# A change to a kernel

A Trainium2 kernel in raw Bass. Each change is traced through the code before it is run; then its result is given, and at the end why.

## The inputs

From the reference program:

~~~python
kernel_name = 'mk_seq_postln_d1_jaxref_r8_45ca34'
_drawn_inputs = setup_inputs
def setup_inputs(seed: int=0):
    np.random.seed(seed)
    _w = jnp.asarray
    def _L0_attn_setup():
        import jax, jax.numpy as jnp
        import numpy as np
        D_MODEL = 128
        NUM_HEADS = 16
        D_HEAD = D_MODEL // NUM_HEADS
        LAMBDA_INIT = 0.8
        EPS = 1e-05
        B, N = (4, 128)
        key = jax.random.key(seed)
        ks = jax.random.split(key, 10)
        w_scale = 1.0 / np.sqrt(D_MODEL)
        d2 = 2 * D_HEAD * NUM_HEADS
        return {'X': jax.random.normal(ks[0], (B, N, D_MODEL), jnp.float32), 'Wq': jax.random.normal(ks[1], (d2, D_MODEL), jnp.float32) * w_scale, 'Wk': jax.random.normal(ks[2], (d2, D_MODEL), jnp.float32) * w_scale, 'Wv': jax.random.normal(ks[3], (d2, D_MODEL), jnp.float32) * w_scale, 'Wo': jax.random.normal(ks[4], (D_MODEL, d2), jnp.float32) * w_scale, 'lq1': jax.random.normal(ks[5], (NUM_HEADS, D_HEAD), jnp.float32), 'lk1': jax.random.normal(ks[6], (NUM_HEADS, D_HEAD), jnp.float32), 'lq2': jax.random.normal(ks[7], (NUM_HEADS, D_HEAD), jnp.float32), 'lk2': jax.random.normal(ks[8], (NUM_HEADS, D_HEAD), jnp.float32), 'rms_scale': jnp.ones((2 * D_HEAD,), jnp.float32)}
    _L0_attn_in = _L0_attn_setup()
    def _L0_ffn_setup():
        import jax, jax.numpy as jnp
        import numpy as np
        key = jax.random.key(seed)
        k0, k1, k2, k3 = jax.random.split(key, 4)
        B, S, D, F, E = (8, 256, 128, 256, 8)
        x = jax.random.normal(k0, (B, S, D), dtype=jnp.float32)
        Wg = jax.random.normal(k1, (D, E), dtype=jnp.float32) * 0.02
        W1 = jax.random.normal(k2, (E, D, F), dtype=jnp.float32) * 0.02
        W2 = jax.random.normal(k3, (E, F, D), dtype=jnp.float32) * 0.02
        return {'x': x, 'Wg': Wg, 'W1': W1, 'W2': W2}
    _L0_ffn_in = _L0_ffn_setup()
    _d = {'L0_attn_X': _L0_attn_in['X'], 'L0_attn_Wq': _L0_attn_in['Wq'], 'L0_attn_Wk': _L0_attn_in['Wk'], 'L0_attn_Wv': _L0_attn_in['Wv'], 'L0_attn_Wo': _L0_attn_in['Wo'], 'L0_attn_lq1': _L0_attn_in['lq1'], 'L0_attn_lk1': _L0_attn_in['lk1'], 'L0_attn_lq2': _L0_attn_in['lq2'], 'L0_attn_lk2': _L0_attn_in['lk2'], 'L0_attn_rms_scale': _L0_attn_in['rms_scale'], 'L0_ffn_Wg': _L0_ffn_in['Wg'], 'L0_ffn_W1': _L0_ffn_in['W1'], 'L0_ffn_W2': _L0_ffn_in['W2']}
    _x0 = _d['L0_attn_X']
    _d['L0_attn_X'] = jax.random.normal(jax.random.fold_in(jax.random.key(seed), 1), (2, 1024, 128), dtype=_x0.dtype)
    del _x0
    return _d
def setup_inputs(seed=0):
    import zlib
    import numpy as np
    out = dict(_drawn_inputs(seed))
    spreads = {'L0_attn_rms_scale': (1.0, 0.2)}
    factors = {'L0_ffn_Wg': 8.0, 'L0_ffn_W1': 8.0, 'L0_ffn_W2': 8.0}
    for name, (base, spread) in spreads.items():
        noise = np.random.default_rng([zlib.crc32(name.encode()), seed]).standard_normal(out[name].shape)
        drawn = base * np.exp(spread * noise) if base else spread * noise
        out[name] = jnp.asarray(drawn.astype(out[name].dtype))
    for name, factor in factors.items():
        out[name] = (out[name] * factor).astype(out[name].dtype)
    return out
~~~

## The kernel

This version passes the check below. Parts that the changes do not touch are left out, as marked.

~~~python
from contextlib import ExitStack
import concourse.bass as bass
from concourse import mybir
ALU = mybir.AluOpType
ACT = mybir.ActivationFunctionType
AX = mybir.AxisListType
F32 = mybir.dt.float32
BF16 = mybir.dt.bfloat16
I32 = mybir.dt.int32
B, N, D = 2, 1024, 128
H, DH = 16, 8
E, F = 8, 256
T = B * N
CAP = T // E
LAMBDA_INIT, EPS = 0.8, 1e-5
SCALE = float(DH) ** -0.5
P = 128
BANK = 512
NT = N // P
TT = T // P
MAPS = 4
GB = 2 * H // MAPS
G = B * GB
ROWS = 9 * DH
SROWS = ROWS + 2
NBUF = 3
NRING = 4
NRING_B = 3
NSLOT = 6
COLS = 4
MAX_TILES = [7, 6, 4, 5, 0, 3, 1, 2]
FIRST_TILES = [3, 0, 1, 2, 7, 6, 4, 5]
SHIFT_LAG = 6
PIECE = 256
LEAD, LAG = 0.3, 0.26
FAR = 1 << 40
MAP_ORDER = (0, 2, 1, 3)
def taken(c0, c1):
    if c1 - c0 == MAPS:
        return slice(0, MAPS), [(c, c) for c in MAP_ORDER]
    if c1 - c0 == 2:
        return slice(c0 // 2, MAPS, 2), [(c0 // 2 + 2 * k, k) for k in range(2)]
    return slice(MAP_ORDER[c0], MAP_ORDER[c0] + 1), [(MAP_ORDER[c0], 0)]
def mirrored(c):
    return c // 2 == 1
def spans(lo, hi):
    out = []
    while lo < hi:
        end = min(hi, (lo // BANK + 1) * BANK)
        out.append((lo, end))
        lo = end
    return out
LOAD_INC = 6 * 16
N_SMALL = P // (2 * DH) + 9
N_QK = B * 2 * 2 * 2
N_FIRST_QK = 4
N_EARLY_QK = 5
N_PROJ = N_QK + TT
PROJ_BANKS = 4
PROJ_FIRST = 9
PROJ_EVERY = 2
PROJ_ORDER = list(range(PROJ_FIRST)) + [i + d for i in range(PROJ_FIRST, N_QK) for d in (0, N_QK - PROJ_FIRST)] + list(range(2 * N_QK - PROJ_FIRST, N_PROJ))
STORED = [range(N_FIRST_QK), range(N_FIRST_QK, 6), range(6, 11), range(11, N_QK)]
SLOT_STORES = {1: 1, 2: 2, 4: 3}
WARM = 9
N_BITS = 30
SEARCH = N_BITS // 2
QUADS = TT // 4
HALF_Q = QUADS // B
N_HID = E * 2 * QUADS
Y_SOON = 3
Y_BLOCKS = [(4 * q, 4 * q + 4) for q in range(QUADS - 1)] + [(TT - 4, TT - 1), (TT - 1, TT)]
Y_UNITS = [(j, e) for j in range(len(Y_BLOCKS)) for e in range(E)]
Y_BANKS = [3, 4, 0, 5, 6, 7]
def max_units(tiles):
    out = []
    for i in tiles:
        for n, (a, z) in enumerate(spans(0, P * (i + 1))):
            maps = max(1, 1 << (BANK // (z - a)).bit_length() - 1)
            out += [(i, n, c, c + min(maps, MAPS), a, z) for c in range(0, MAPS, min(maps, MAPS))]
    return out
def holds_diagonal(unit):
    return unit[-1] > P * unit[0]
TILES = [(0, s) for s in range(NT // 2)] + [(1, s) for s in range(NT)]
NTILE = len(TILES)
def tile_span(j):
    half, s = TILES[j]
    return max(P * s, BANK * half), BANK * (half + 1)
def masked(j):
    return tile_span(j)[0] == P * TILES[j][1]
def tile_of(unit):
    return TILES.index((unit[3] // BANK, unit[0]))
def score_units(j):
    a, z = tile_span(j)
    maps = min(MAPS, max(1, 1 << (BANK // (z - a)).bit_length() - 1))
    return [(TILES[j][1], c, c + maps, a, z) for c in range(0, MAPS, maps)]
def pieces(j):
    a, z = tile_span(j)
    step_by = PIECE if TILES[j][1] else BANK
    return [(lo, min(lo + step_by, z)) for lo in range(a, z, step_by)]
def width(unit):
    return (unit[-1] - unit[-2]) * (unit[-3] - unit[-4])
MAX_ITEMS = [max_units(MAX_TILES if g else FIRST_TILES) for g in range(G)]
N_SCORE = [len(score_units(j)) for j in range(NTILE)]
def plan():
# ... lines 106 to 109 left out
    for g in range(G):
        at = 0
        for unit in MAX_ITEMS[g]:
            streams["a"].append((g - 1 - LEAD + at / total, "max", g, unit))
            at += width(unit) + 62
    rows = [i for i, x in enumerate(streams["a"]) if x[3] == MAX_ITEMS[x[2]][-1]]
    for g in reversed(range(G)):
        at = min(rows[g] + 1 + (SHIFT_LAG if g else 1), len(streams["a"]))
# ... lines 118 to 120 left out
    for g in range(G):
        at = 0
        for j in range(NTILE):
            mine = score_units(j)
            for k, unit in enumerate(mine):
                streams["b"].append((g + (at + sizes[j] * k / len(mine)) / total, "score", g, unit))
            cut = pieces(j)
            for k, span in enumerate(cut):
                streams["p"].append((g + LAG + (at + sizes[j] * k / len(cut)) / total, "product", g, (j, span)))
            at += sizes[j]
# ... lines 131 to 141 left out
    def dense_step():
        nonlocal dve
        name, q = steps.pop(0)
        dve = max(dve, now + fill) + {"heads": 1300, "project": 2150, "x1": 650, "logits": 250}[name]
        dense_at[name, q] = dve + 100
        if (name, q) == ("project", HALF_Q - 1):
            dve += 2500
            for k in range(HALF_Q):
                dve += 1250
                dense_at["normal", k] = dve + 100
    def dense_ready():
        name, q = steps[0]
        if name == "heads":
            return dense_at.get(("heads", q - 1) if q else ("begin", 0), FAR)
        if name == "project":
            return max(dense_at["heads", q], dense_at["project", q - 1] if q else 0)
        return dense_at["normal" if name == "x1" else "x1", q]
# ... lines 159 to 173 left out
    def after_mask():
        nonlocal pool
        if stages and stages[0][0] <= pool:
            _, g, k = stages.pop(0)
            pool += (1060, 850, 735)[k]
            pool_order.append(("norm", g, k))
            if k < 2:
                stages.insert(0, (pool + 100, g, k + 1))
# ... lines 182 to 202 left out
    def flush_copies(start):
        nonlocal act
        while copies and copies[0][0] <= start:
            at, g, half = copies.pop(0)
            act = max(act, at) + 477
            act_order.append(("copy", g, half))
            copied[g, half] = act + 130
            if half:
                outs.extend([(act + 130 + wake, g, 0), (act + 130 + wake, g, 1)])
# ... lines 212 to 304 left out
PE_ORDER, DVE_ORDER, ACT_ORDER, POOL_ORDER = plan()
A_PLACE, A_LAST, B_THROUGH, B_OUT = {}, {}, {}, {}
# ... lines 307 to 329 left out
def build(nc, X, XT, WqT, WkT, WvT, WoT, lq1, lk1, lq2, lk2, rms, Wg, W1, W2, c_ident, c_causal, c_same, c_before,
          c_weight, c_step, c_causal2, c_ident2, c_keep, out):
    parts_dram = nc.dram_tensor("parts", (2, 3, G * MAPS * DH, N), BF16).ap()
    first_dram = nc.dram_tensor("first", (3, 2, 2, MAPS * DH, BANK), BF16).ap()
    ctx = ExitStack()
    with ctx:
        def sb(name, shape, dt=F32):
            return ctx.enter_context(nc.sbuf_tensor(name, shape, dt))
        def sem(name):
            return ctx.enter_context(nc.semaphore(name))
        x_tok = sb("x_tok", [P, TT, D])
        xT = sb("xT", [P, T])
# ... lines 342 to 352 left out
        before = sb("before", [P, P])
# ... lines 354 to 365 left out
        def operand(whole, first, g, rows, c, a, z):
            if g:
                return whole[g % NBUF][0:rows, c, a:z]
            at = (a // BANK * MAPS + c) * BANK
            return first[0:rows, at + a % BANK:at + a % BANK + z - a]
        p_at = NBUF * nq
        probs = [arena[:, p_at + k * nq // 2:p_at + (k + 1) * nq // 2].rearrange("p (c n) -> p c n", c=MAPS) for k in range(NSLOT)]
        group_sb = a_b[:, 2 * nq:2 * nq + 3 * BANK].rearrange("p (r n) -> p r n", r=3)
# ... lines 374 to 377 left out
        rest = sb("rest", [P, 2, BANK])
# ... lines 379 to 396 left out
        def m_part(r):
            return m_parts[:, r, :].rearrange("p (h z) -> p h z", z=3 * m_half)[:, :, 0:m_half]
# ... lines 399 to 435 left out
        bank = [ctx.enter_context(nc.psum_tensor(f"bank{i}", [P, BANK], F32)) for i in range(8)]
# ... lines 437 to 451 left out
        s_pool_const = sem("s_pool_const")
        s_proj = sem("s_proj")
        s_gproj = sem("s_gproj")
        s_hi = sem("s_hi")
        s_rest = sem("s_rest")
        s_mid = sem("s_mid")
        s_lo = sem("s_lo")
        s_block = sem("s_block")
        s_brest = sem("s_brest")
# ... lines 461 to 493 left out
        s_prob = sem("s_prob")
        s_prt = sem("s_prt")
        s_count = sem("s_count")
        s_total = sem("s_total")
        s_tie = sem("s_tie")
        s_tiesum = sem("s_tiesum")
        s_selt = sem("s_selt")
        s_sel = sem("s_sel")
        s_gate = sem("s_gate")
        s_hid = sem("s_hid")
        s_gelu = sem("s_gelu")
        s_y = sem("s_y")
        s_yacc = sem("s_yacc")
        s_var = sem("s_var")
        s_std = sem("s_std")
        s_final = sem("s_final")
        s_out = sem("s_out")
        block = ctx.enter_context(nc.Block())
        def proj_bank(i):
            return bank[NRING + PROJ_ORDER.index(i) % PROJ_BANKS]
        def heads_bank(q):
            return 3 if q == 3 else 0
        def project_bank(q):
            return 0 if q == 3 else 2
        def x1_bank(q):
            return q % HALF_Q + q // HALF_Q
        def logits_bank(q):
            return 2 + q // HALF_Q
        def first_q_rows(h, r):
            rows, at, width, part = slice(3 * r * DH, 3 * (r + 1) * DH), h * MAPS * BANK, MAPS * BANK, 4 * MAPS * DH * BANK
            src = bass.AP(first_dram.tensor, r * part + h * DH * width, [[width, DH], [0, 3], [1, width]])
            return first_q[rows, at:at + width], src
        def first_k_rows(h, r):
            rows, at, width, part = slice(3 * r * DH, 3 * (r + 1) * DH), h * MAPS * BANK, MAPS * BANK, 4 * MAPS * DH * BANK
            src = bass.AP(first_dram.tensor, (2 + h) * DH * width, [[width, DH], [part, 3], [1, width]])
            return first_k[rows, at:at + width], src
        @block.sync
        def _(sp):
            sp.dma_start(xT[:, 0:BANK], XT[:, 0:BANK]).then_inc(s_x, 16)
            sp.dma_start(wq[:, :], WqT).then_inc(s_x, 16)
            sp.dma_start(xT[:, BANK:N], XT[:, BANK:N]).then_inc(s_xrest, 16)
            sp.wait_ge(s_x, 16 * 2)
            sp.dma_start(xT[:, N:T], XT[:, N:T]).then_inc(s_x2, 16)
            sp.dma_start(wv[:, :], WvT).then_inc(s_x2, 16)
            sp.dma_start(causal[:, BANK - P:BANK], c_causal).then_inc(s_masks, 16)
            sp.dma_start(ident[:, :], c_ident).then_inc(s_masks, 16)
            def store_first(r):
                sp.dma_start(first_dram[r].rearrange("q h f n -> (q h f) n"), group_sb[:, r, :]).then_inc(s_first[r], 16)
            def store(u):
                b, half, t0, qk = u // 8, u // 4 % 2, u // 2 % 2 * BANK, u % 2
                p0 = MAPS * DH if u < N_FIRST_QK else 0
                f0 = (2 * b + half) * P
                sp.dma_start(parts_dram[qk, :, f0 + p0:f0 + P, t0:t0 + BANK].rearrange("r p n -> p r n"),
                             part_sb[u][p0:P, :, :]).then_inc(s_stored[[u in x for x in STORED].index(True)], 16)
            def load(g):
                buf, row, group, part = g % NBUF, MAPS * N, MAPS * DH * N, G * MAPS * DH * N
                for r in range(3):
                    rows = slice(3 * r * DH, 3 * (r + 1) * DH)
                    q_src = bass.AP(parts_dram.tensor, g * group + r * part, [[row, DH], [0, 3], [1, row]])
                    k_src = bass.AP(parts_dram.tensor, g * group + 3 * part, [[row, DH], [part, 3], [1, row]])
                    sp.dma_start(q_op[buf][rows, :, :].rearrange("p c n -> p (c n)"), q_src).then_inc(s_load[buf], 16)
                    sp.dma_start(k_op[buf][rows, :, :].rearrange("p c n -> p (c n)"), k_src).then_inc(s_load[buf], 16)
            def shift(g):
                sp.wait_ge(s_afree, A_PLACE["shift", g] + 1)
                for r in range(2):
                    sp.dma_start(a_b[ROWS + r:ROWS + r + 1, g % NBUF * nq:(g % NBUF + 1) * nq].rearrange("a (x q) -> a x q", q=P),
                                 mT[r * MAPS * NT:(r + 1) * MAPS * NT, :]).then_inc(s_shift, 16)
            for r, done in enumerate((s_hi, s_mid, s_lo)):
                sp.wait_ge(done, 1)
                store_first(r)
            sp.wait_ge(s_pool_const, 1)
            for r in range(2):
                sp.wait_ge(s_first[r], 16)
                sp.dma_start(*first_q_rows(0, r)).then_inc(s_half[0], 16)
            sp.wait_ge(s_first[2], 16)
            for r in range(3):
                sp.dma_start(*first_k_rows(0, r)).then_inc(s_half[0], 16)
            sp.dma_start(*first_q_rows(0, 2)).then_inc(s_half[0], 16)
            for r in range(3):
                sp.dma_start(*first_q_rows(1, r)).then_inc(s_half[1], 16)
                sp.dma_start(*first_k_rows(1, r)).then_inc(s_half[1], 16)
            sp.dma_start(identb2[:, :].bitcast(I32), c_ident2).then_inc(s_mirror, 16)
            sp.dma_start(keep, c_keep).then_inc(s_mirror, 16)
            for m, v in enumerate((lq1, lk1, lq2, lk2)):
                sp.dma_start(lvec[:, m, :, :].rearrange("p h d -> p (h d)"),
                             v.rearrange("(a h) d -> a (h d)", a=1).partition_broadcast(P)).then_inc(s_lam, 16)
            for u in range(N_EARLY_QK):
                sp.wait_ge(s_lo, u + 2)
                store(u)
            sp.wait_ge(s_stored[0], 16 * len(STORED[0]))
            load(1)
            for u in range(N_EARLY_QK, N_QK):
                sp.wait_ge(s_blo, u - N_EARLY_QK + 1)
                store(u)
            shift(0)
            load(2)
            for k in range(1, len(STORED)):
                sp.wait_ge(s_stored[k], 16 * len(STORED[k]))
            small = [(rmscol[2 * DH * r:2 * DH * (r + 1), :], rms.rearrange("(n a) -> n a", a=1)) for r in range(P // (2 * DH))]
            small += [(same[:, :], c_same), (before[:, :], c_before),
                      (wo[:, :, :], WoT.rearrange("(a p) n -> p a n", p=P)), (wg[:, :], Wg),
                      (w1[:, :, :], W1.rearrange("e p f -> p e f")),
                      (w2[:, :, :, :], W2.rearrange("e (a p) n -> p e a n", p=P)),
                      (x_tok[:, :, :], X.rearrange("b (t p) d -> p (b t) d", p=P)),
                      (weight[:, :, :], c_weight.unsqueeze(0).partition_broadcast(P)),
                      (change[:, :, :], c_step.unsqueeze(0).partition_broadcast(P))]
# ... lines 600 to 602 left out
            for g in range(2, G):
# ... lines 604 to 606 left out
                shift(g)
            for j, (t0, t1) in enumerate(Y_BLOCKS):
                sp.wait_ge(s_final, j + 1)
                b, n0 = t0 // NT, t0 % NT * P
# ... lines 611 to 614 left out
        def _(pool):
# ... lines 616 to 623 left out
            def block_low(k):
                pool.wait_ge(s_bmid, k + 1)
                nc.gpsimd.tensor_tensor(out=part_sb[N_EARLY_QK + k][:, 2, :], in0=block_sb[:, k % 6, :],
                                        in1=part_sb[N_EARLY_QK + k][:, 1, :], op=ALU.subtract).then_inc(s_blo, 1)
            for k in range(N_QK - N_EARLY_QK):
                pool.wait_ge(s_block, k + 1)
                nc.gpsimd.tensor_tensor(out=block_sb[:, k % 6, :], in0=block_sb[:, k % 6, :],
                                        in1=part_sb[N_EARLY_QK + k][:, 0, :], op=ALU.subtract).then_inc(s_brest, 1)
                if k >= 1:
                    block_low(k - 1)
            block_low(N_QK - N_EARLY_QK - 1)
            pool.wait_ge(s_vcopy, TT)
            nc.gpsimd.tensor_copy(v_grp[:, 0, :, :, 0:2 * DH], v_all[:, 0, :, :, :]).then_inc(s_vgrp, 1)
            def waited(s, value):
                pool.wait_ge(s, value)
                pool.sem_inc(s_seen, 1)
            def over_sums(g):
                if g:
                    waited(s_ochain, 3 * g)
                waited(s_rinv, g + 1)
                nc.gpsimd.tensor_tensor(out=o_norm[:, :, :, :].rearrange("p t c d -> p (t c) d"),
                                        in0=o_tr[:, :, :, 0:2 * DH].rearrange("p t c d -> p (t c) d"),
                                        in1=rinv[:, :, :].rearrange("p t c -> p (t c)").unsqueeze(2).broadcast_to([P, NT * MAPS, 2 * DH]),
                                        op=ALU.mult).then_inc(s_ochain, 1)
            def weigh_second(g):
                waited(s_ochain, 3 * g + 1)
                if g == 0:
                    waited(s_nlam, 4)
                pool.sem_inc(s_ouse, 1)
                lam = nlam[:, g, :]
                for h in range(2):
                    last = nc.gpsimd.tensor_tensor(out=o_two[:, :, h, :], in0=o_norm[:, :, 2 * h + 1, :],
                                                   in1=lam[:, h:h + 1].unsqueeze(1).broadcast_to([P, NT, 2 * DH]), op=ALU.mult)
                last.then_inc(s_ochain, 1)
            def add_maps(g):
                waited(s_ochain, 3 * g + 2)
                nc.gpsimd.tensor_tensor(out=o_all[:, 1 + g, :, :, :], in0=o_norm[:, :, 0:MAPS:2, :],
                                        in1=o_two[:, :, :, :], op=ALU.add).then_inc(s_ochain, 1)
            first_mask = True
            for kind, g, what in POOL_ORDER:
                if kind == "mask":
# ... lines 665 to 667 left out
                                            fill=0.0, base=0, pattern=[[0, 2], [1, P]], channel_multiplier=-1)
                    if first_mask:
                        pool.wait_ge(s_mirror, 32)
                        first_mask = False
                    nc.gpsimd.tensor_tensor(out=probs[slot][:, 2:4, 0:P].bitcast(I32), in0=probs[slot][:, 2:4, 0:P].bitcast(I32),
                                            in1=keep.unsqueeze(1).broadcast_to([P, 2, P]), op=ALU.mult).then_inc(s_mask, 1)
                elif kind == "values":
                    nc.gpsimd.tensor_copy(v_grp[:, g % NBUF, :, :, 0:2 * DH].rearrange("p h t d -> p (h t) d"),
                                          v_all[:, g, :, :, :].rearrange("p h t d -> p (h t) d")).then_inc(s_vgrp, 1)
                else:
                    (over_sums, weigh_second, add_maps)[what](g)
        @block.scalar
        def _(act):
            nc.scalar.dma_start(wk[:, :], WkT).then_inc(s_wk, 16)
            nc.scalar.dma_start(causal2[:, BANK - P:BANK], c_causal2).then_inc(s_causal2, 16)
            def early(k):
                return (group_sb, bank[1]) if k == 0 else (part_sb[k - 1], proj_bank(k - 1))
            def mid(k):
                act.wait_ge(s_rest, k + 1)
                nc.scalar.activation(early(k)[0][:, 1, :], rest[:, k % 2, :], ACT.Copy).then_inc(s_mid, 1)
            for k in range(1 + N_EARLY_QK):
                if k:
                    act.wait_ge(s_proj, k)
                else:
                    act.wait_ge(s_gproj, 1)
                nc.scalar.activation(early(k)[0][:, 0, :], early(k)[1][:, :], ACT.Copy).then_inc(s_hi, 1)
                if k >= 1:
                    mid(k - 1)
            mid(N_EARLY_QK)
            def block_mid(k):
                act.wait_ge(s_brest, k + 1)
                nc.scalar.activation(part_sb[N_EARLY_QK + k][:, 1, :], block_sb[:, k % 6, :], ACT.Copy).then_inc(s_bmid, 1)
            def copy_values(t):
                act.wait_ge(s_vproj, t + 1)
                b, i = t // NT, t % NT
                nc.scalar.activation(v_all[:, b * GB:(b + 1) * GB, :, i, :],
                                     proj_bank(N_QK + t)[:, 0:2 * DH * H].rearrange("p (h g d) -> p g h d", g=GB, h=2),
                                     ACT.Copy).then_inc(s_vcopy, 1)
            for u in range(N_EARLY_QK, N_QK):
                k = u - N_EARLY_QK
                act.wait_ge(s_proj, u + 1)
                if k >= 6:
                    act.wait_ge(s_blo, k - 5)
                nc.scalar.activation(block_sb[:, k % 6, :], proj_bank(u)[:, :], ACT.Copy)
                nc.scalar.activation(part_sb[u][:, 0, :], proj_bank(u)[:, :], ACT.Copy).then_inc(s_block, 1)
                if u >= PROJ_FIRST:
                    copy_values(u - PROJ_FIRST)
                if k >= 1:
                    block_mid(k - 1)
            block_mid(N_QK - N_EARLY_QK - 1)
            for t in range(N_QK - PROJ_FIRST, TT):
                copy_values(t)
            act.wait_ge(s_stored[0], 16 * len(STORED[0]))
            def copy_out(g, half):
                act.wait_ge(s_pfree, NSLOT + g * NTILE + (NTILE if half else NT // 2))
                nc.scalar.activation(oT[:, half * BANK:(half + 1) * BANK], pv[:, :], ACT.Copy).then_inc(s_ocopy, 1)
            def out_transposed(g, half, idx):
                if half == 0 and g:
                    act.wait_ge(s_ouse, g)
                act.wait_ge(s_bfill, COLS * (idx + 1))
                nc.scalar.activation(o_tr[:, 4 * half:4 * half + 4, :, :].rearrange("p t c d -> p (t c d)"), ring_b[idx % NRING_B][:, :],
                                     ACT.Copy).then_inc(s_bfree, 1)
            def score(g, unit, idx):
                s, c0, c1, a, z = unit
# ... lines 732 to 754 left out
            def exponentials(b):
                act.wait_ge(s_lgsub, b + 1)
                nc.scalar.activation(key[:, b * NT:(b + 1) * NT, :], pr[:, b * NT:(b + 1) * NT, :], ACT.Exp).then_inc(s_lgexp, 1)
            exponentials(0)
            for kind, i in late_order():
# ... lines 760 to 768 left out
                elif kind == "heads":
                    act.wait_ge(s_oct, i + 1)
                    nc.scalar.activation(ocT[1][:, i % HALF_Q, 0:2, :, :].rearrange("p t a n -> p (t a n)"), bank[heads_bank(i)][:, :], ACT.Copy)
                    nc.scalar.activation(ocT[1][:, i % HALF_Q, 2:4, :, :].rearrange("p t a n -> p (t a n)"), bank[heads_bank(i) + 1][:, :],
                                         ACT.Copy).then_inc(s_octc, 1)
                elif kind == "x1":
                    act.wait_ge(s_x1t, i + 1)
                    nc.scalar.activation(xT[:, i * BANK:(i + 1) * BANK], bank[x1_bank(i)][:, :], ACT.Copy).then_inc(s_x1tc, 1)
                elif kind == "exp":
                    exponentials(i)
            for j, (t0, t1) in enumerate(Y_BLOCKS):
                act.wait_ge(s_var, j + 1)
                nc.scalar.activation(rstd[:, t0:t1], rstd[:, t0:t1], ACT.Sqrt).then_inc(s_std, 1)
        @block.vector
        def _(dve):
            nc.vector.memset(ones[:, :], 1.0).then_inc(s_warm, 1)
            nc.vector.memset(causal[:, 0:BANK - P], 0.0)
            nc.vector.memset(causal2[:, 0:BANK - P], 0.0).then_inc(s_const, 1)
            nc.vector.memset(m_parts[:, :, :], 0.0)
            nc.vector.memset(m_raw[:, :, :, :, :], -3.0e38).then_inc(s_const, 1)
            def early(k):
                return (group_sb, bank[1]) if k == 0 else (part_sb[k - 1], proj_bank(k - 1))
            def low(k):
                dve.wait_ge(s_mid, k + 1)
                nc.vector.tensor_tensor(out=early(k)[0][:, 2, :], in0=rest[:, k % 2, :], in1=early(k)[0][:, 1, :],
                                        op=ALU.subtract).then_inc(s_lo, 1)
            for k in range(1 + N_EARLY_QK):
                dve.wait_ge(s_hi, k + 1)
                if k >= 2:
                    dve.wait_ge(s_lo, k - 1)
                nc.vector.tensor_tensor(out=rest[:, k % 2, :], in0=early(k)[1][:, :], in1=early(k)[0][:, 0, :],
                                        op=ALU.subtract).then_inc(s_rest, 1)
                if k >= 1:
                    low(k - 1)
            low(N_EARLY_QK)
            dve.wait_ge(s_masks, 16 * 2)
            nc.vector.tensor_copy(identb[:, :], ident[:, :]).then_inc(s_const, 1)
            def weigh_vectors():
                dve.wait_ge(s_lam, 16 * 4)
                nc.vector.tensor_tensor(out=lprod[:, :, :, :], in0=lvec[:, 0:4:2, :, :], in1=lvec[:, 1:4:2, :, :], op=ALU.mult).then_inc(s_nlam, 1)
                dve.wait_ge(s_nlam, 1)
                nc.vector.tensor_reduce(out=lsum[:, :, :], in_=lprod[:, :, :, :], axis=AX.X, op=ALU.add).then_inc(s_nlam, 1)
            def weigh_maps():
                dve.wait_ge(s_lexp, 1)
                for b in range(B):
                    nc.vector.scalar_tensor_tensor(out=nlam[:, b * GB:(b + 1) * GB, :].rearrange("p g h -> p (g h)"),
                                                   in0=lexp[:, 1, :], scalar=-LAMBDA_INIT, in1=lexp[:, 0, :],
                                                   op0=ALU.add, op1=ALU.subtract).then_inc(s_nlam, 1)
            dve.wait_ge(s_const, 3)
            dve.wait_ge(s_causal2, 16)
            def take_max(g, unit, slot):
# ... lines 820 to 823 left out
                if holds_diagonal(unit):
                    for c, k in places:
                        here = slice(k * w, (k + 1) * w)
                        last = nc.vector.tensor_tensor_reduce(out=summed[:, slot, here], in0=src[:, here],
                                                              in1=(causal2 if mirrored(c) else causal)[:, BANK - w:BANK], scale=1.0,
                                                              scalar=-3.0e38, op0=ALU.add, op1=ALU.max, accum_out=to[:, c:c + 1])
                    return last
                return nc.vector.tensor_reduce(out=to[:, these], in_=src[:, 0:(c1 - c0) * w].rearrange("p (c k) -> p c k", k=w),
                                               axis=AX.X, op=ALU.max)
            def split_max(g, k):
                if k == 0:
                    dve.wait_ge(s_afree, A_LAST[g] + 1)
                    dve.wait_ge(s_mchain, 3 * g)
                    nc.vector.tensor_reduce(out=m_neg[:, :], in_=m_raw[:, g % 2, :, :, :].rearrange("p c t n -> p (c t) n"),
                                            axis=AX.X, op=ALU.max, negate=True).then_inc(s_mchain, 1)
                elif k == 1:
                    dve.wait_ge(s_mchain, 3 * g + 1)
                    nc.vector.tensor_copy(m_part(0), m_neg[:, :].rearrange("p (h z) -> p h z", h=2)).then_inc(s_mchain, 1)
                else:
                    dve.wait_ge(s_mchain, 3 * g + 2)
                    nc.vector.tensor_tensor(out=m_part(1), in0=m_neg[:, :].rearrange("p (h z) -> p h z", h=2), in1=m_part(0),
                                            op=ALU.subtract).then_inc(s_mchain, 1)
            def copy_shift(g, idx):
                if g:
                    dve.wait_ge(s_shift, 32 * g)
                nc.vector.tensor_copy(mT[:, :], ring_a[idx % NRING][0:2 * MAPS * NT, 0:P]).then_inc(s_afree, 1)
            def invert_sums(g):
                dve.wait_ge(s_bfree, B_OUT[g])
                nc.vector.reciprocal(rinv[:, :, :], o_tr[:, :, :, 2 * DH]).then_inc(s_rinv, 1)
            idx = 0
            for kind, g, what in DVE_ORDER:
# ... lines 855 to 872 left out
            def link(ins):
                chain[0] += 1
                ins.then_inc(s_dchain, 1)
                dve.wait_ge(s_dchain, chain[0])
            V = nc.vector
            def invert_root(x, n):
                g, s = guess[:, 0:n], step[:, 0:n]
                link(V.tensor_scalar(g.bitcast(I32), x.bitcast(I32), 1, None, ALU.logical_shift_right))
                link(V.tensor_scalar(g.bitcast(I32), g.bitcast(I32), -1.0, float(0x5F3759DF), ALU.mult, ALU.add))
                for k in range(3):
                    link(V.scalar_tensor_tensor(out=s, in0=g, scalar=-0.5, in1=g, op0=ALU.mult, op1=ALU.mult))
                    link(V.tensor_tensor(out=s, in0=s, in1=x, op=ALU.mult))
                    link(V.scalar_tensor_tensor(out=x if k == 2 else g, in0=s, scalar=1.5, in1=g, op0=ALU.add, op1=ALU.mult))
            def squares(g0, g1):
                b = g0 // GB
                n = (g1 - g0) * NT * 2
                at = sq_at[b] + (g0 - b * GB) * NT * 2 * 2 * DH
                sq = arena[:, at:at + n * 2 * DH].rearrange("p (n d) -> p n d", d=2 * DH)
                flat = o_all[:, 1 + g0:1 + g1, :, :, :].rearrange("p g t h d -> p (g t h) d")
                link(V.tensor_tensor(out=sq, in0=flat, in1=flat, op=ALU.mult))
                link(V.tensor_reduce(out=ss[:, g0 * NT * 2:g1 * NT * 2], in_=sq, axis=AX.X, op=ALU.add))
            def normalise_heads(b):
                n = GB * NT * 2
                ssb = ss[:, b * n:(b + 1) * n]
                link(V.tensor_scalar(ssb, ssb, 1.0 / (2 * DH), EPS, ALU.mult, ALU.add))
                invert_root(ssb, n)
                inv = ssb.rearrange("p (g t h) -> p g t h", g=GB, t=NT)
                for h in range(2):
                    last = V.tensor_tensor(out=o_tok[b][:, :, :, h, :].rearrange("p t g d -> p g t d"),
                                           in0=o_all[:, 1 + b * GB:1 + (b + 1) * GB, :, h, :],
                                           in1=inv[:, :, :, h].unsqueeze(3).broadcast_to([P, GB, NT, 2 * DH]), op=ALU.mult)
                last.then_inc(s_onorm, 1)
            def quad_stats(x, t0, t1):
                for t in range(t0, t1):
                    last = V.bn_stats(stats[:, t, :], x[:, t, :])
                link(last)
                for t in range(t0, t1):
                    last = V.bn_aggr(mv[:, t, :], stats[:, t, :])
                link(last)
                return V.tensor_scalar(rstd[:, t0:t1], mv[:, t0:t1, 1], EPS, None, ALU.add)
            def quad_normalised(x, t0, t1):
                for t in range(t0, t1):
                    last = V.tensor_scalar(x[:, t, :], x[:, t, :], mv[:, t, 0:1], rstd[:, t:t + 1], ALU.subtract, ALU.mult)
                return last
            def residual(q):
                dve.wait_ge(s_proj_o, q + 1)
                xq = x_tok[:, 4 * q:4 * q + 4, :].rearrange("p t d -> p (t d)")
                V.tensor_tensor(out=xq, in0=bank[project_bank(q)][:, :], in1=xq, op=ALU.add).then_inc(s_x1sum, 1)
                dve.wait_ge(s_x1sum, q + 1)
                link(quad_stats(x_tok, 4 * q, 4 * q + 4))
            def first_layernorm(b):
                invert_root(rstd[:, b * NT:(b + 1) * NT], NT)
                for q in range(b * HALF_Q, (b + 1) * HALF_Q):
                    quad_normalised(x_tok, 4 * q, 4 * q + 4).then_inc(s_x1, 1)
            def router_logits(b):
                tiles = slice(b * NT, (b + 1) * NT)
                dve.wait_ge(s_logit, (b + 1) * HALF_Q)
                at = b * NT * E
                link(V.tensor_copy(lg[:, tiles, :], bank[logits_bank(b * HALF_Q)][:, at:at + NT * E].rearrange("p (t e) -> p t e", e=E)))
                link(V.tensor_reduce(out=rt1[:, tiles], in_=lg[:, tiles, :], axis=AX.X, op=ALU.max))
                V.tensor_tensor(out=pr[:, tiles, :], in0=lg[:, tiles, :], in1=rt1[:, tiles].unsqueeze(2).broadcast_to([P, NT, E]),
                                op=ALU.subtract).then_inc(s_lgsub, 1)
            dve.wait_ge(s_w, 16 * N_SMALL)
            link(V.tensor_scalar(wo[:, :, :], wo[:, :, :], rmscol[:, 0:1], 1.0 - LAMBDA_INIT, ALU.mult, ALU.mult))
# ... lines 937 to 949 left out
            for q in range(HALF_Q):
                dve.wait_ge(s_x1t, q + 1)
                V.tensor_copy(xT[:, q * BANK:(q + 1) * BANK], bank[x1_bank(q)][:, :]).then_inc(s_x1tc, 1)
            router_logits(0)
            V.tensor_copy(sameb[:, :], same[:, :])
# ... lines 955 to 966 left out
            def wide(x):
                return x.unsqueeze(2).broadcast_to([P, TT, E])
# ... lines 969 to 993 left out
            link(V.tensor_scalar(need[:, :], bank[1][:, 8:9], -1.0, float(CAP), ALU.mult, ALU.add))
            link(V.tensor_tensor(out=need[:, :], in0=need[:, :], in1=bank[1][:, 16:17], op=ALU.subtract))
            link(V.scalar_tensor_tensor(out=cmp2[:, :], in0=scan[:, :], scalar=need[:, 0:1], in1=cmp2[:, :],
                                        op0=ALU.is_le, op1=ALU.mult))
# ... lines 998 to 1014 left out
            dve.wait_ge(s_gate, 1)
            for j, (t0, t1) in enumerate(Y_BLOCKS):
                for e in range(E):
                    i = Y_UNITS.index((j, e))
                    dve.wait_ge(s_y, i + 1)
                    if e >= 1:
                        dve.wait_ge(s_yacc, i)
                    for t in range(t0, t1):
                        last = V.scalar_tensor_tensor(out=y[:, t, :], in0=bank[Y_BANKS[i % len(Y_BANKS)]][:, (t - t0) * D:(t - t0 + 1) * D],
                                                      scalar=gate[:, t, e:e + 1], in1=(y if e else x_tok)[:, t, :],
                                                      op0=ALU.mult, op1=ALU.add)
                    last.then_inc(s_yacc, 1)
                dve.wait_ge(s_yacc, (j + 1) * E)
                quad_stats(y, t0, t1).then_inc(s_var, 1)
                dve.wait_ge(s_std, j + 1)
                link(V.reciprocal(rstd[:, t0:t1], rstd[:, t0:t1]))
                quad_normalised(y, t0, t1).then_inc(s_final, 1)
        @block.tensor
        def _(pe):
            def projection(i):
                place = PROJ_ORDER.index(i)
                dst, last = proj_bank(i), PROJ_ORDER[place - PROJ_BANKS] if place >= PROJ_BANKS else -1
                if 0 <= last < N_EARLY_QK:
                    pe.wait_ge(s_rest, last + 2)
                elif N_EARLY_QK <= last < N_QK:
                    pe.wait_ge(s_block, last - N_EARLY_QK + 1)
                elif last >= N_QK:
                    pe.wait_ge(s_vcopy, last - N_QK + 1)
                if i < N_QK:
                    b, half, w, t0 = i // 8, i // 4 % 2, (wq, wk)[i % 2], i // 2 % 2 * BANK
                    nc.tensor.matmul(dst[:, :], w[:, half * P:(half + 1) * P],
                                     xT[:, b * N + t0:b * N + t0 + BANK], start=True, stop=True).then_inc(s_proj, 1)
                else:
                    t = i - N_QK
                    heads_of = wv[:, :].rearrange("p (g h d) -> p g h d", g=GB, h=2)
                    for h in range(2):
                        for j in range(COLS):
                            b = t * P + 32 * (COLS - 1 - j if h else j)
                            at = dst[32 * j:32 * (j + 1), h * DH * H:(h + 1) * DH * H].rearrange("p (g d) -> p g d", g=GB)
                            last = nc.tensor.matmul(at, xT[:, b:b + 32], heads_of[:, :, h, :], start=True, stop=True)
                    last.then_inc(s_vproj, 1)
            pe.wait_ge(s_warm, 1)
            for i in range(WARM):
                nc.tensor.matmul(bank[0][:, 0:P], ones[:, :], ones[:, :], start=True, stop=True)
            def keep_busy(cols, dst=bank[0], at=0):
                nc.tensor.matmul(dst[:, at:at + cols], wq[:, 0:P], xT[:, 0:cols], start=True, stop=True)
            def keep_shape():
                for j in range(COLS):
                    nc.tensor.matmul(pv[32 * j:32 * (j + 1), :], identb[:, 32 * j:32 * (j + 1)],
                                     identb[:, :].unsqueeze(1).broadcast_to([P, BANK // P, P]), start=True, stop=True)
            pe.wait_ge(s_x, 16 * 2)
            for j, w in enumerate((wq, wk)):
                if w is wk:
                    pe.wait_ge(s_wk, 16)
                for h in range(2):
                    if (w, h) == (wq, 1):
                        pe.wait_ge(s_xrest, 16)
                    last = nc.tensor.matmul(bank[1][64 * j + 32 * h:64 * j + 32 * (h + 1), :], w[:, 0:MAPS * DH],
                                            xT[:, h * BANK:(h + 1) * BANK], start=True, stop=True)
            last.then_inc(s_gproj, 1)
            for i in range(PROJ_BANKS):
                projection(i)
            for i in range(PROJ_BANKS, PROJ_FIRST - 1):
                keep_busy(PIECE, bank[2 + i // 2 % 2], i % 2 * PIECE)
                projection(i)
            pe.wait_ge(s_x2, 16 * 2)
            keep_busy(PIECE)
            projection(PROJ_FIRST - 1)
            keep_busy(BANK)
            lanes = [0] * COLS
            sums_in = [[[False] * BANK for j in range(COLS)] for k in range(NRING_B)]
            def in_turn(columns):
                at = 0
                for j in sorted(range(COLS), key=lambda j: (lanes[j], columns[j])):
                    at = max(at, lanes[j])
                    lanes[j] = at + columns[j]
                    yield j
            def max_unit(g, unit, idx):
                i, n, c0, c1, a, z = unit
                if idx >= NRING:
                    pe.wait_ge(s_afree, idx - NRING + 1)
                places = taken(c0, c1)[1]
                for c, k in places:
                    rows = [COLS - 1 - j if mirrored(c) else j for j in range(COLS)]
                    cols = [z - a - (P - 32 * (b + 1) if holds_diagonal(unit) else 0) for b in rows]
                    for j in in_turn(cols):
                        q0, at = i * P + 32 * rows[j], k * (z - a)
                        last = nc.tensor.matmul(ring_a[idx % NRING][32 * j:32 * (j + 1), at:at + cols[j]],
                                                operand(q_op, first_q, g, ROWS, c, q0, q0 + 32),
                                                operand(k_op, first_k, g, ROWS, c, a, a + cols[j]), start=True, stop=True)
                        if (c, k) == places[-1]:
                            last.then_inc(s_afill, 1)
            def shift_unit(g, idx):
                pe.wait_ge(s_mchain, 3 * (g + 1))
                pe.wait_ge(s_afree, idx - NRING + 1)
                if g == 0:
                    pe.wait_ge(s_mirror, 32)
                for h, unit_matrix in enumerate((identb, identb2)):
                    for r in range(2):
                        last = nc.tensor.matmul(ring_a[idx % NRING][MAPS * NT * r:MAPS * NT * (r + 1), 0:P],
                                                m_parts[:, r, MAPS * NT * h:MAPS * NT * (h + 1)], unit_matrix[:, :],
                                                start=h == 0, stop=h == 1)
                        last.then_inc(s_afill, 1)
            def score_unit(g, unit, idx):
# ... lines 1119 to 1122 left out
                for c, k in places:
# ... lines 1124 to 1127 left out
                    for j in in_turn([z - a - x for x in skip]):
                        k0 = s * P + 32 * rows[j]
                        sums_in[idx % NRING_B][j][at + skip[j]:at + z - a] = [False] * (z - a - skip[j])
                        last = nc.tensor.matmul(ring_b[idx % NRING_B][32 * j:32 * (j + 1), at + skip[j]:at + z - a],
                                                operand(k_op, first_k, g, SROWS, c, k0, k0 + 32),
                                                operand(q_op, first_q, g, SROWS, c, a + skip[j], z), start=True, stop=True)
                        if (c, k) == places[-1]:
                            last.then_inc(s_bfill, 1)
            def out_unit(g, half, idx):
                pe.wait_ge(s_ocopy, 2 * g + half + 1)
                pe.wait_ge(s_bfree, idx - NRING_B + 1)
                for t in range(4):
                    last = nc.tensor.transpose(ring_b[idx % NRING_B][:, t * P:(t + 1) * P],
                                               oT[:, half * BANK + t * P:half * BANK + (t + 1) * P], ident[:, :])
                    last.then_inc(s_bfill, 1)
                lanes[:] = [0] * COLS
                sums_in[idx % NRING_B] = [[True] * BANK for j in range(COLS)]
            def products(g, j, span):
                a, z = span
# ... lines 1147 to 1155 left out
                for c in in_turn([4 * (z - a)] * COLS):
                    last = nc.tensor.matmul(pv[32 * c:32 * c + 32, a - half * BANK:z - half * BANK],
                                            v_grp[:, g % NBUF, c // 2, s, :],
                                            probs[tile % NSLOT][:, c, a - base:z - base],
# ... lines 1160 to 1162 left out
            def heads(q):
                pe.wait_ge(s_onorm, q // HALF_Q + 1)
                if 1 <= q < HALF_Q:
                    pe.wait_ge(s_octc, q)
                for t in range(4):
                    for a in range(2):
                        last = nc.tensor.transpose(bank[heads_bank(q) + t // 2][:, (t % 2 * 2 + a) * P:(t % 2 * 2 + a + 1) * P],
                                                   o_tok[q // HALF_Q][:, 4 * (q % HALF_Q) + t, 4 * a:4 * a + 4, :, :].rearrange("p g h d -> p (g h d)"),
                                                   ident[:, :])
                last.then_inc(s_oct, 1)
            def project(q):
                pe.wait_ge(s_octc, q + 1)
                if q:
                    pe.wait_ge(s_x1sum, q)
                for t in range(4):
                    for a in range(2):
                        last = nc.tensor.matmul(bank[project_bank(q)][:, t * D:(t + 1) * D], ocT[q // HALF_Q][:, q % HALF_Q, t, a, :],
                                                wo[:, a, :], start=a == 0, stop=a == 1)
                last.then_inc(s_proj_o, 1)
            def x1_transposed(q):
                pe.wait_ge(s_x1, q + 1)
                for t in range(4):
                    last = nc.tensor.transpose(bank[x1_bank(q)][:, t * P:(t + 1) * P], x_tok[:, 4 * q + t, :], ident[:, :])
                last.then_inc(s_x1t, 1)
            def logits(q):
                pe.wait_ge(s_x1tc, q + 1)
                for t in range(4 * q, 4 * q + 4):
                    last = nc.tensor.matmul(bank[logits_bank(q)][:, t * E:(t + 1) * E], xT[:, t * P:(t + 1) * P], wg[:, :],
                                            start=True, stop=True)
                last.then_inc(s_logit, 1)
# ... lines 1193 to 1229 left out
            def hidden(i):
                b, e, f, q = i // (2 * HALF_Q * E), i // (2 * HALF_Q) % E, i // HALF_Q % 2, i % HALF_Q
                if i >= 3:
                    pe.wait_ge(s_gelu, i - 2)
                n0 = (b * HALF_Q + q) * BANK
                nc.tensor.matmul(bank[5 + i % 3][:, :], w1[:, e, f * P:(f + 1) * P], xT[:, n0:n0 + BANK],
                                 start=True, stop=True).then_inc(s_hid, 1)
            def expert_out(i):
                j, e = Y_UNITS[i]
# ... lines 1239 to 1252 left out
            for kind, i in late_order():
# ... lines 1254 to 1257 left out
                elif kind == "probs":
                    pe.wait_ge(s_prob, 1)
                    nc.tensor.transpose(bank[0][:, 0:P], pr[:, :, :].rearrange("p t e -> p (t e)"), ident[:, :]).then_inc(s_prt, 1)
                elif kind == "search":
                    pe.wait_ge(s_count, i + 1)
                    nc.tensor.matmul(bank[1][:, 0:3], sameb[:, :], cnt[:, 0:3], start=True, stop=True).then_inc(s_total, 1)
                elif kind == "ties":
                    pe.wait_ge(s_tie, 1)
                    nc.tensor.matmul(bank[1][:, 8:9], sameb[:, :], cnt[:, 0:1], start=True, stop=True)
                    nc.tensor.matmul(bank[1][:, 16:17], beforeb[:, :], cnt[:, 1:2], start=True, stop=True).then_inc(s_tiesum, 1)
                elif kind == "y":
                    expert_out(i)
                elif kind == "picked":
                    pe.wait_ge(s_selt, 1)
                    nc.tensor.transpose(bank[2][:, 0:P], selT[:, :], ident[:, :]).then_inc(s_sel, 1)
            for i in range(Y_SOON, len(Y_UNITS)):
                expert_out(i)
_INS = ["X", "XT", "WqT", "WkT", "WvT", "WoT", "lq1", "lk1", "lq2", "lk2", "rms", "Wg", "W1", "W2",
        "c_ident", "c_causal", "c_same", "c_before", "c_weight", "c_step",
        "c_causal2", "c_ident2", "c_keep"]
def kernel(**inputs):
# ... lines 1279 to 1310 left out
    args = [nc.dram_tensor(n, a.shape, mybir.dt.from_np(a.dtype), kind="ExternalInput").ap() for n, a in ins.items()]
    args.append(nc.dram_tensor("out", (B, N, D), F32, kind="ExternalOutput").ap())
# ... lines 1313 to 1315 left out
~~~

## The check

Each version is built for the chip and then run in the instruction-level simulator with its race detector on. The run must end, and the outputs must be finite and agree with the reference within bounds. A version can fail by a data race, a semaphore race, a deadlock, NaN or inf, wrong values, a read of memory that it has not written, or a refusal by the build. The simulator fills memory that was never written with NaN and refuses most reads of bytes that still belong to an earlier tile.

## Change 1, to the kernel above

~~~diff
--- before.py
+++ after.py
@@ -63,6 +63,7 @@
 STORED = [range(N_FIRST_QK), range(N_FIRST_QK, 6), range(6, 11), range(11, N_QK)]
 SLOT_STORES = {1: 1, 2: 2, 4: 3}
 WARM = 9
+HALVES = (slice(0, PIECE), slice(PIECE, BANK))
 N_BITS = 30
 SEARCH = N_BITS // 2
 QUADS = TT // 4
@@ -509,6 +510,8 @@
         s_final = sem("s_final")
         s_out = sem("s_out")
         block = ctx.enter_context(nc.Block())
+        def group_half(c):
+            return bank[3 if c.start else 1][:, 0:PIECE]
         def proj_bank(i):
             return bank[NRING + PROJ_ORDER.index(i) % PROJ_BANKS]
         def heads_bank(q):
@@ -559,7 +562,7 @@
                     sp.dma_start(a_b[ROWS + r:ROWS + r + 1, g % NBUF * nq:(g % NBUF + 1) * nq].rearrange("a (x q) -> a x q", q=P),
                                  mT[r * MAPS * NT:(r + 1) * MAPS * NT, :]).then_inc(s_shift, 16)
             for r, done in enumerate((s_hi, s_mid, s_lo)):
-                sp.wait_ge(done, 1)
+                sp.wait_ge(done, 2)
                 store_first(r)
             sp.wait_ge(s_pool_const, 1)
             for r in range(2):
@@ -578,7 +581,7 @@
                 sp.dma_start(lvec[:, m, :, :].rearrange("p h d -> p (h d)"),
                              v.rearrange("(a h) d -> a (h d)", a=1).partition_broadcast(P)).then_inc(s_lam, 16)
             for u in range(N_EARLY_QK):
-                sp.wait_ge(s_lo, u + 2)
+                sp.wait_ge(s_lo, u + 3)
                 store(u)
             sp.wait_ge(s_stored[0], 16 * len(STORED[0]))
             load(1)
@@ -683,15 +686,18 @@
             def early(k):
                 return (group_sb, bank[1]) if k == 0 else (part_sb[k - 1], proj_bank(k - 1))
             def mid(k):
+                act.wait_ge(s_rest, k + 2)
+                nc.scalar.activation(early(k)[0][:, 1, :], rest[:, k % 2, :], ACT.Copy).then_inc(s_mid, 1)
+            act.wait_ge(s_gproj, 1)
+            for c in HALVES:
+                nc.scalar.activation(group_sb[:, 0, c], group_half(c), ACT.Copy).then_inc(s_hi, 1)
+            for k, c in enumerate(HALVES):
                 act.wait_ge(s_rest, k + 1)
-                nc.scalar.activation(early(k)[0][:, 1, :], rest[:, k % 2, :], ACT.Copy).then_inc(s_mid, 1)
-            for k in range(1 + N_EARLY_QK):
-                if k:
-                    act.wait_ge(s_proj, k)
-                else:
-                    act.wait_ge(s_gproj, 1)
+                nc.scalar.activation(group_sb[:, 1, c], rest[:, 0, c], ACT.Copy).then_inc(s_mid, 1)
+            for k in range(1, 1 + N_EARLY_QK):
+                act.wait_ge(s_proj, k)
                 nc.scalar.activation(early(k)[0][:, 0, :], early(k)[1][:, :], ACT.Copy).then_inc(s_hi, 1)
-                if k >= 1:
+                if k >= 2:
                     mid(k - 1)
             mid(N_EARLY_QK)
             def block_mid(k):
@@ -789,16 +795,22 @@
             def early(k):
                 return (group_sb, bank[1]) if k == 0 else (part_sb[k - 1], proj_bank(k - 1))
             def low(k):
-                dve.wait_ge(s_mid, k + 1)
+                dve.wait_ge(s_mid, k + 2)
                 nc.vector.tensor_tensor(out=early(k)[0][:, 2, :], in0=rest[:, k % 2, :], in1=early(k)[0][:, 1, :],
                                         op=ALU.subtract).then_inc(s_lo, 1)
-            for k in range(1 + N_EARLY_QK):
+            for k, c in enumerate(HALVES):
                 dve.wait_ge(s_hi, k + 1)
+                nc.vector.tensor_tensor(out=rest[:, 0, c], in0=group_half(c), in1=group_sb[:, 0, c], op=ALU.subtract).then_inc(s_rest, 1)
+            for k, c in enumerate(HALVES):
+                dve.wait_ge(s_mid, k + 1)
+                nc.vector.tensor_tensor(out=group_sb[:, 2, c], in0=rest[:, 0, c], in1=group_sb[:, 1, c], op=ALU.subtract).then_inc(s_lo, 1)
+            for k in range(1, 1 + N_EARLY_QK):
+                dve.wait_ge(s_hi, k + 2)
                 if k >= 2:
-                    dve.wait_ge(s_lo, k - 1)
+                    dve.wait_ge(s_lo, k)
                 nc.vector.tensor_tensor(out=rest[:, k % 2, :], in0=early(k)[1][:, :], in1=early(k)[0][:, 0, :],
                                         op=ALU.subtract).then_inc(s_rest, 1)
-                if k >= 1:
+                if k >= 2:
                     low(k - 1)
             low(N_EARLY_QK)
             dve.wait_ge(s_masks, 16 * 2)
@@ -1035,7 +1047,7 @@
                 place = PROJ_ORDER.index(i)
                 dst, last = proj_bank(i), PROJ_ORDER[place - PROJ_BANKS] if place >= PROJ_BANKS else -1
                 if 0 <= last < N_EARLY_QK:
-                    pe.wait_ge(s_rest, last + 2)
+                    pe.wait_ge(s_rest, last + 3)
                 elif N_EARLY_QK <= last < N_QK:
                     pe.wait_ge(s_block, last - N_EARLY_QK + 1)
                 elif last >= N_QK:
@@ -1069,8 +1081,9 @@
                 for h in range(2):
                     if (w, h) == (wq, 1):
                         pe.wait_ge(s_xrest, 16)
-                    last = nc.tensor.matmul(bank[1][64 * j + 32 * h:64 * j + 32 * (h + 1), :], w[:, 0:MAPS * DH],
-                                            xT[:, h * BANK:(h + 1) * BANK], start=True, stop=True)
+                    for c in HALVES:
+                        last = nc.tensor.matmul(group_half(c)[64 * j + 32 * h:64 * j + 32 * (h + 1), :], w[:, 0:MAPS * DH],
+                                                xT[:, h * BANK + c.start:h * BANK + c.stop], start=True, stop=True)
             last.then_inc(s_gproj, 1)
             for i in range(PROJ_BANKS):
                 projection(i)
~~~

### Trace

1. The hunks in order.
 - `HALVES` is added as two slices, 0:256 and 256:512.
 - `group_half(c)` maps the first slice to `bank[1][:, 0:256]` and the second to `bank[3][:, 0:256]`.
 - SP now waits for 2 on `s_hi`, `s_mid`, `s_lo` before `store_first`, and for `u + 3` on `s_lo` before early stores.
 - Scalar fills `group_sb` planes 0 and 1 by halves. Its early loop starts at k=1, and `mid` waits for `k + 2`.
 - Vector fills `rest[:, 0, c]` and `group_sb[:, 2, c]` by halves. Its waits move by one and the loop starts at k=1.
 - `projection` waits `s_rest >= last + 3`.
 - The group matmuls become eight of 256 columns, over banks 1 and 3.

2. Name and slice check. `PIECE` is 256 and `BANK` is 512, both defined above `HALVES`. `c.start` is 0 for the first slice (bank 1) and 256 for the second (bank 3). No use precedes the definition.

3. Group matmuls. For j=0 (wq), h=0, the outputs are partitions 0:32 of banks 1 and 3, from `xT[:, 0:256]` and `xT[:, 256:512]`. Both lie in the first load, covered by `pe.wait_ge(s_x, 32)`. For h=1, `pe.wait_ge(s_xrest, 16)` precedes reads of columns 512:768 and 768:1024. For wk, `s_wk` is waited on first, and the outputs are partitions 64:96 and 96:128. The last trip reads 768:1024 and writes bank 3, partitions 96:128. So all four quadrants of both banks have columns 0:256 written. Each output is 1 KiB per partition, inside one bank, at a quadrant start.

 Does a second `start=True` spoil an open sum? Each bank and quadrant receives exactly one group matmul with stop also set, so nothing is being accumulated.

4. Does `s_gproj` cover all eight? The increment sits on the last matmul. The Trainium skill's TensorE page states that matmuls start and complete in program order, so the count of 1 covers bank 1 as well as bank 3. Scalar waits on it before both copies.

5. Scalar counts. `s_hi`: halves give 1 and 2, then k=1..5 give 3..7. `s_mid`: halves give 1, 2. At k=1 no mid is called. k=2 calls mid(1), through k=5 calling mid(4), and then `mid(N_EARLY_QK)` is mid(5). These are increments 3..7. No k is missed or repeated.

6. Vector counts. `s_rest`: halves 1, 2, then k gives k+2, up to 7. `s_lo`: halves 1, 2, then low(1)..low(5) give 3..7. Against the waits:
 - Rest half 0 waits `s_hi >= 1` and half 1 waits 2.
 - Rest at k waits `s_hi >= k + 2`: 3 for k=1, 7 for k=5, the exact increment for that plane.
 - `mid(k)` waits `s_rest >= k + 2` and `low(k)` waits `s_mid >= k + 2`; both match.
 Each of these semaphores is incremented by one engine only in the printed lines, so no wait can be met by another engine's increment.

7. Reuse of `rest`. Half operations use slot 0. k=1 writes slot 1, with no earlier user. k=2 writes slot 0 after `dve.wait_ge(s_lo, 2)`, which means both `group_sb[:, 2, c]` subtractions finished. Those had waited for `s_mid` 1 and 2, so Scalar's reads of slot 0 are done too. k=3 writes slot 1 after `s_lo >= 3`, which is low(1), issued in trip k=2. k=5 waits `s_lo >= 5`, which is low(3), issued in trip 4. Both order and liveness hold.

8. Same-engine read after write on Vector. The skill's VectorE page warns that the drain alone does not protect this. `group_sb[:, 2, c]` reads `rest[:, 0, c]`, written two instructions earlier by Vector. It waits `s_mid >= k + 1`, and that Scalar copy had waited `s_rest >= k + 1`. The round trip closes it for each half: half 0 needs `s_rest` 1 and `s_mid` 1, half 1 needs 2 and 2.

9. Bank sharing between Scalar and Vector. While Vector reads bank 1 (after `s_hi` 1), Scalar may be reading the second half. That is bank 3, so no bank is shared. Vector reads bank 3 only after `s_hi >= 2`, when Scalar's read is complete. Scalar's next PSUM read is bank 4. For k=1 Vector reads bank 4 after `s_hi >= 3`.

10. Bank 3 has another writer. `keep_busy(PIECE, bank[2 + i // 2 % 2], i % 2 * PIECE)` runs for i=4..7. i=4 and 5 give bank 2; i=6 gives bank 3 columns 0:256, and i=7 bank 3 columns 256:512. Can i=6 overwrite or collide with the group half? The Tensor queue passed `projection(4)` and `projection(5)` first. There `last` is `PROJ_ORDER[0]` = 0 and `PROJ_ORDER[1]` = 1, so the waits are `s_rest >= 3` and `s_rest >= 4`. `s_rest` 2 is Vector's completed read of bank 3, itself after Scalar's `s_hi` 2. So both readers are finished before i=6. The keep-busy at i=4 precedes any such wait, but it touches bank 2 only.

11. Banks 4..7 under the shifted count. `projection(4)` overwrites bank 4, last read by rest k=1, increment 3 = 0+3. `projection(8)` has last=4 and waits 7, the final value, so it is reachable. From `projection(9)` the `s_block` branch is unchanged. Ring use of banks 1 and 3 by `max_unit` comes later on the Tensor queue than that wait for 7.

12. SP. `store_first(0)` waits `s_hi >= 2`, so plane 0 is whole. Planes 1 and 2 wait 2 on `s_mid` and `s_lo`. Early `store(u)` needs low(u+1), increment u+3: 3 for u=0, 7 for u=4. The lower planes are ordered by the hi, rest, mid, lo chain. `load(2)` overwriting the `group_sb` bytes follows `s_first` waits in this same queue, after every writer reached its full group count.

13. Could the reordered loops block? Scalar's mid halves precede its hi for k=1. They need only `s_rest` 1 and 2, which need `s_hi` 1 and 2, already issued. Vector's low halves need those mids. Then hi k=1 needs `s_proj` 1, which is produced without any `s_rest` wait since projections 0..3 have last = -1. `projection(4)` then gets `s_rest` 3. No cycle forms.

14. Data placement. `first_dram[r]` takes partition 64j+32h+f with 512 columns. `group_sb[:, r, 0:256]` comes from bank 1 (tokens 512h+0..255) and 256:512 from bank 3 (512h+256..511). This matches one 512-column matmul, and the subtraction splits are elementwise.

15. Left-out lines of `before_vector`, `ready`, `take_max` and the `score` parts could hold waits on these semaphores; the printed code shows none left unshifted. The riskiest new access is bank 3 against `keep_busy` at i=6, closed by `pe.wait_ge(s_rest, last + 3)` in `projection(4)`. Counts, slots and banks all agree, so the forecast is a pass.

Verdict before the run: it passes the check (chance of passing: 94 in 100).

### Result

The version read memory that it had not written, or went out of bounds.

~~~text
RuntimeError: Attempt to read data for psum tensor bank1 (id: 2) accessed memory that's partially uninitialized
~~~

## Trying a fix

The message names a read of `bank1` that covers some unwritten bytes. The eight group matmuls write only columns 0:256 of it, and `keep_busy` never addresses it. For group 0, `FIRST_TILES` begins with tile 3: four units of 512 columns, the second likely in bank 1 (the definition of `ring_a` is left out). On this diagonal unit `max_unit` stops each 32-row block early, at 416, 448, 480 or 512 columns, but `take_max` reads all 512 and adds the mask. The old 512-column group matmul had left finite values there. Its narrowing through `group_half` set off the fault. The columns of 256:512 that a block stops short of need an earlier finite write. The warm-up matmuls can supply it, since two `keep_busy` calls fill bank 0. Bank 3 is filled by the calls at i=6 and 7.

~~~diff
--- before.py
+++ after.py
@@ -1068,5 +1068,5 @@
             pe.wait_ge(s_warm, 1)
             for i in range(WARM):
-                nc.tensor.matmul(bank[0][:, 0:P], ones[:, :], ones[:, :], start=True, stop=True)
+                nc.tensor.matmul(bank[1][:, PIECE + i % 2 * P:PIECE + (i % 2 + 1) * P], ones[:, :], ones[:, :], start=True, stop=True)
             def keep_busy(cols, dst=bank[0], at=0):
                 nc.tensor.matmul(dst[:, at:at + cols], wq[:, 0:P], xT[:, 0:cols], start=True, stop=True)
~~~

Nine warm-up matmuls alternate over columns 256:384 and 384:512 of bank 1 on all partitions, before any reader and in Tensor queue order before the first max unit. Together with the group halves they fill the bank. No count changes and no accumulation is open. Bank 0 still gets `keep_busy(BANK)`. The stale value becomes 128, which the mask should outweigh; its size is not printed. A left-out reader of bank 0 is the other risk, and it is small. Chance of passing: 92 in 100.

The patched version passed the check.

The pass confirms that writing columns 256:512 of `bank[1]` early removes the refused read. It does not confirm which left-out lines place and read the ring, and the patched version was not run on a chip. The patch cures the fault: the warm-up products are real writes, with no wait added and both halves kept. "stops each 32-row block early" is false: `cols` for b=3 is the full 512.

## Why change 1 failed

The rule comes from the stated check: a read may touch no byte of PSUM that has not been written, even where a mask is added to it. Before the change, the group matmuls over all of `bank[1]` protected the trimmed diagonal units there.

On a chip (not run), the PSUM page says old data persists between kernels. Residue plus the mask would enter the max: modest values should be harmless, huge ones not. The mask's size is not printed, so harm is unclear.

The trace in hindsight. Step 3 went wrong by stopping early. It found columns 0:256 of both banks written and did not ask who had relied on columns 256:512 of `bank[1]`. Step 11 reached the ring's use of banks 1 and 3 but checked only order, not whether each slot is fully written before it is read.

A coverage list of the writes before the max units would have shown bank 0 whole, banks 2 and 3 in two halves each, and bank 1 half empty.

Step 10 treated the `keep_busy` calls only as possible overwriters of bank 3, not as the writes that make ring banks readable. Step 15 therefore named the wrong riskiest place, and its conclusion that the banks all agree was false. The semaphore counts in steps 5 to 7 and 11 recount correctly.

To carry over. When a change narrows or moves a PSUM write, list which partitions and columns of the old bank lose their only early writer, then check every later read there that covers more than the remaining writes before it, such as the full-width read of a masked diagonal block.
